# A change to a kernel

A Trainium2 kernel in raw Bass. Each change is traced through the code before it is run; then its result is given, and at the end why.

## The inputs

From the reference program:

~~~python
kernel_name = 'mk_perceiver_d2_seqx_r2_5acb4f'
~~~

The reference program's inputs, by name, type and shape:

~~~text
x: float32 [32, 32, 512]
ctx_1024: float32 [32, 257, 512]
L0_xattn_Wq: float32 [512, 512]
L0_xattn_bq: float32 [512]
L0_xattn_Wk: float32 [512, 512]
L0_xattn_bk: float32 [512]
L0_xattn_Wv: float32 [512, 512]
L0_xattn_bv: float32 [512]
L0_xattn_Wo: float32 [512, 512]
L0_xattn_bo: float32 [512]
L0_attn_Wq: float32 [512, 512]
L0_attn_Wk: float32 [512, 512]
L0_attn_Wv: float32 [512, 512]
L0_attn_gate_w: float32 [512, 512]
L0_attn_gate_b: float32 [512]
L0_attn_p_w: float32 [512, 512]
L0_attn_p_b: float32 [512]
L0_attn_out_w: float32 [512, 512]
L0_attn_out_b: float32 [512]
L0_attn_clock_w: float32 [512, 16]
L0_attn_clock_b: float32 [16]
L0_attn_ln1_g: float32 [512]
L0_attn_ln1_b: float32 [512]
L0_attn_ln2_g: float32 [512]
L0_attn_ln2_b: float32 [512]
L0_attn_mlp_w1: float32 [512, 2048]
L0_attn_mlp_b1: float32 [2048]
L0_attn_mlp_w2: float32 [2048, 512]
L0_attn_mlp_b2: float32 [512]
L0_ffn_Wg: float32 [512, 2048]
L0_ffn_bg: float32 [2048]
L0_ffn_Wu: float32 [512, 2048]
L0_ffn_bu: float32 [2048]
L0_ffn_Wd: float32 [2048, 512]
L0_ffn_bd: float32 [512]
L0_ffn_Wq: float32 [512, 512]
L0_ffn_keys: float32 [4, 64, 2, 64]
L0_ffn_down_embed: float32 [2048, 512]
L0_ffn_up_embed: float32 [2048, 512]
L1_xattn_ln_g: float32 [512]
L1_xattn_ln_b: float32 [512]
L1_xattn_Wq: float32 [512, 1024]
L1_xattn_Wkv: float32 [512, 2048]
L1_xattn_Wm: float32 [512, 1024]
L1_xattn_Wo: float32 [1024, 512]
L1_xattn_bo: float32 [512]
L1_attn_A: float32 [128]
L1_attn_Wb: float32 [512, 128]
L1_attn_bb: float32 [128]
L1_attn_Wc: float32 [128, 512]
L1_attn_bc: float32 [512]
L1_attn_Wd: float32 [512, 512]
L1_attn_bd: float32 [512]
L1_attn_Wdelta: float32 [512, 128]
L1_attn_bdelta: float32 [128]
L1_ffn_fast_b: float32 [16, 16]
L1_ffn_w_fc: float32 [2048, 512]
L1_ffn_w_proj: float32 [512, 2048]
L1_ffn_u: float32 [2048, 16]
L1_ffn_v: float32 [16, 512]
L1_ffn_gate: float32 []
~~~

## The kernel

This version passes the check below. Parts that the changes do not touch are left out, as marked.

~~~python
import numpy as np
import concourse.bass as bass
from concourse import mybir
from contextlib import ExitStack
B, L, D = 32, 32, 512
N = B * L
M = 257
KT_ = D // 128
TT = N // 128
C2 = N // 512
F = 2048
NQ = F // 512
TOPK = int(2 * np.log(L))
NKEYS, NEXP, PH = 64, 2048, 4
# ... lines 15 to 20 left out
def constant_tables():
# ... lines 22 to 27 left out
    base = np.where(np.arange(32)[None, :] < 17, np.cos(ang), np.sin(ang))
# ... lines 29 to 61 left out
TABLE_AT, at = {}, 0
# ... lines 63 to 71 left out
COLUMN_AT, at = {}, 0
# ... lines 73 to 76 left out
def perceiver(nc, dram, out):
# ... lines 78 to 83 left out
    with ctx:
        def sb(name, shape, dt=f32):
            return ctx.enter_context(nc.sbuf_tensor(name, shape, dt))
        def sem(name):
            return ctx.enter_context(nc.semaphore(name))
# ... lines 89 to 93 left out
        def col(name, i=0, rows=128):
            a = COLUMN_AT[name] + i
            return cols[0:rows, a:a + 1]
        XT = sb("XT", [128, 4, N])
        small = sb("small", [128, 64])
# ... lines 99 to 104 stand in the diff
            Y = shared("Y", [128, 4, N])
            XN = shared("XN", [128, 4, N])
            H = shared("H", [128, 2, 4, N])
# ... lines 108 to 128 stand in the diff
        tern_up, tern_down = sb("tern_up", [128, 2, 4, 512], f32r), sb("tern_down", [128, 16, 512], f32r)
        def region(spec, base=R, limit=RN):
            got, at = {}, 0
            for name, shape in spec:
                n = int(np.prod(shape))
                ap = base[:, at:at + n]
                if len(shape) == 2:
                    ap = ap.rearrange("p (a b) -> p a b", a=shape[0])
                elif len(shape) == 3:
                    ap = ap.rearrange("p (a b c) -> p a b c", a=shape[0], b=shape[1])
                got[name] = ap
                at += n
            assert at <= limit, (at, limit)
            return got
        banks = [ctx.enter_context(nc.psum_tensor(f"bank{i}", [128, 512], f32)) for i in range(8)]
        act_bank_full, act_bank_free = sem("act_bank_full"), sem("act_bank_free")
        dve_bank_full, dve_bank_free = sem("dve_bank_full"), sem("dve_bank_free")
        slot_full = [sem(f"slot_full{i}") for i in range(6)]
# ... lines 147 to 153 left out
        cx_ready, top_ready, topexp_ready = sem("cx_ready"), sem("top_ready"), sem("topexp_ready")
        w_ready, w_stored, m_loaded, mt_ready, m_zero = (sem("w_ready"), sem("w_stored"), sem("m_loaded"),
                                                         sem("mt_ready"), sem("m_zero"))
        ln_sq, ln_out = sem("ln_sq"), sem("ln_out")
# ... lines 158 to 164 stand in the diff
        class Units:
            def __init__(self, banks):
                self.banks, self.at, self.n = banks, {}, 0
            def new(self, key):
# ... lines 169 to 172 left out
        UA, UV = Units(banks[0:4]), Units(banks[4:8])
        loads, slot_of, load_no, uses = [], {}, {}, [0] * 6
        turn = [0]
        def plan(name, src, slots=None):
            if slots is None:
                s = turn[0] % 6
                turn[0] += 1
            else:
                s = slots
            uses[s] += 1
            slot_of[name], load_no[name] = s, uses[s]
            loads.append((name, s, src))
        def rows4(w, r0=0, c0=0, nc_=512):
            return dram[w][r0:r0 + 512, c0:c0 + nc_].rearrange("(k p) n -> p k n", p=128)
        for n_, w in (("aq", "L0_xattn_Wq"), ("ak", "L0_xattn_Wk"), ("av", "L0_xattn_Wv"), ("ao", "L0_xattn_Wo"),
# ... lines 188 to 211 stand in the diff
        for cc in range(NCH):
            for w, src, off in (("dq", "L1_xattn_Wq", 0), ("dk", "L1_xattn_Wkv", 0), ("dv", "L1_xattn_Wkv", INNER)):
                for h in range(2):
                    plan((w, cc, h), rows4(src, 0, off + 512 * h), h)
            for h in range(2):
                plan(("dw", cc, h), rows4("L1_xattn_Wo", 512 * h), h)
        E_FIRST = len(loads)
        turn[0] = 0
        plan("edb", dram["L1_delta_b"].rearrange("(k p) n -> p k n", p=128))
        plan("ed", rows4("L1_attn_Wd"))
        last_loads = [("ff", 0)] + [("fa", j) for j in range(NQ)] + [("fp", 0)]
# ... lines 223 to 228 stand in the diff
        RA = region([("m", (TT, 128)), ("mt", (TT, 128)), ("qs", (2, 512)), ("junk", (1, 512)), ("C", (1, 8)), ("cx", (8, 4)),
                     ("st", (8, 6)), ("mv", (8, 2)), ("cr", (1, 32)), ("v8", (1, 8)), ("i8", (1, 8)), ("e8", (1, 8)),
                     ("fi8", (1, 8)),
                     ("eq", (6, 32)), ("w2", (2, 32)), ("bq", (1, 512)), ("bk", (1, 512))])
        xtm, ctm = XN[:, :, :].rearrange("p a b -> p (a b)").rearrange("p (t d) -> p t d", t=8), \
            Y[:, :, :].rearrange("p a b -> p (a b)").rearrange("p (t d) -> p t d", t=8)
        LQ, LK = H[:, 0], H[:, 1]
        RL = region([("sq", (2, 2048)), ("r1", (2, 512)), ("r2", (2, 512))])
        RB = region([("v", (8, 512)), ("ot", (4, N)), ("reset", (1, N)), ("ck", (1, N)), ("p", (8, 512)), ("p2", (1, N)),
# ... lines 238 to 250 stand in the diff
                     base=arena[:, 2:4, :, :].rearrange("p s a b -> p (s a b)"), limit=4096)
        gate_buf, p_buf = [H[:, 1, 0, :], H[:, 1, 3, :]], [H[:, 1, 1, :], RB["p2"][:, 0, :]]
        EE = RC["sim"].rearrange("p t n -> p (t n)").rearrange("p (i n) -> p i n", i=2)
        kt = RD["kt"]
        qbd = [RD["qbd"][:, i].rearrange("p (o c) -> p o c", o=8) for i in range(2)]
        ct = RD["ct"].rearrange("p k (b m) -> p k b m", b=2)[:, :, :, 0:256]
        Q1 = Y[:, 0:2].rearrange("p a b -> p (a b)").rearrange("p (o t) -> p o t", o=8)
# ... lines 258 to 277 left out
        def ch(c):
            return slice(512 * c, 512 * c + 512)
        def cs(cc):
            return slice(CT * cc, CT * cc + CT)
        def tl(t):
            return slice(128 * t, 128 * t + 128)
# ... lines 284 to 286 left out
        def _(pe):
            stage = [0]
            mm = nc.tensor.matmul
# ... lines 290 to 293 left out
            def open_act(key):
                u = UA.new(key)
                if u >= 4:
                    pe.wait_ge(act_bank_free, u - 3)
                return UA.banks[u % 4]
            def open_dve(key):
                u = UV.new(key)
                if u >= 4:
                    pe.wait_ge(dve_bank_free, u - 3)
                return UV.banks[u % 4]
            def on_act(key):
                pe.wait_ge(act_bank_free, UA.at[key] + 1)
            def on_dve(key):
                pe.wait_ge(dve_bank_free, UV.at[key] + 1)
            def weight(name):
                pe.wait_ge(slot_full[slot_of[name]], 16 * load_no[name])
            def free_after_act(name):
                released[name] = (act_bank_full, UA.n)
            def free_after_dve(name):
                released[name] = (dve_bank_full, UV.n)
            def linear(bank, w, cols_, x, xc, more=False):
                for k in range(4):
                    last = mm(bank, w[:, k, cols_], x[:, k, xc], start=(k == 0), stop=(k == 3 and not more))
                return last
# ... lines 318 to 404 left out
            def clock_norms_rotations(o):
# ... lines 406 to 410 left out
                for i, w in enumerate(("bq", "bk")):
                    for c in range(C2):
                        on_act((w, o, c))
                        b = open_dve(("r" + w, o, c))
                        mm(b[:, :], tab("rot"), H[:, 0, i, ch(c)], start=True, stop=True).then_inc(dve_bank_full, 1)
                for i, w in enumerate(("bq", "bk")):
                    for c in range(C2):
                        pe.wait_ge(S["b_sq"], 4 * o + 2 * i + c + 1)
                        b = open_act(("n" + w, o, c))
                        mm(b[:, :], tab("head_ones"), H[:, 0, 2 + i, ch(c)], start=True, stop=True).then_inc(act_bank_full, 1)
            def scores(o):
                pe.wait_ge(S["b_qk"], 2 * (o + 1))
                for hf in range(2):
                    for h in range(4):
# ... lines 425 to 432 left out
                        last.then_inc(act_bank_full, 1)
            def values(o):
                for tt in range(TT):
# ... lines 436 to 443 left out
                    last.then_inc(dve_bank_full, 1)
# ... lines 445 to 456 left out
            on_dve(("pv", 3, TT - 1))
            weight("bo")
            for o in range(4):
                for c in range(C2):
                    b = open_dve(("bo", o, c))
                    linear(b[:, :], W("bo"), tl(o), RB["ot"], ch(c)).then_inc(dve_bank_full, 1)
# ... lines 463 to 511 stand in the diff
                if j >= 1:
                    weight(("cf", j - 1))
                for t in range(TT):
                    if j + 1 < NQ:
                        b = open_act(("ce", j + 1, t))
                        linear(b[:, :], W(("ce", j + 1)), tl(t % 4), Y, ch(t // 4)).then_inc(act_bank_full, 1)
                    if 0 <= j < NQ:
                        pe.wait_ge(S["c_p"], TT * j + t + 1)
                        b = open_dve(("pt", j, t))
                        for e in range(4):
                            last = nc.tensor.transpose(b[:, tl(e)], RC["pj"][:, t % 2, tl(e)], tab("ident"))
                        last.then_inc(dve_bank_full, 1)
                    if j >= 1:
# ... lines 525 to 527 left out
                        linear(b[:, :], W(("cf", j - 1)), tl(t % 4), SJ[(j - 1) % 3], ch(t // 4)).then_inc(dve_bank_full, 1)
# ... lines 529 to 554 left out
            last.then_inc(act_bank_full, 1)
            def memory(pr):
                pe.wait_ge(S["d_clo"], pr + 1)
                for o in range(OT1):
                    b = open_act(("mem", pr, o))
                    for k in range(4):
                        wh, wl = wmh[:, o // 4, k, tl(o % 4)], wml[:, o // 4, k, tl(o % 4)]
# ... lines 562 to 664 left out
            def f_up(j, c):
# ... lines 666 to 669 left out
                for o in range(4):
# ... lines 671 to 674 left out
                    mm(b[:, :], RF["uT"][0:16, 0, 512 * j + 128 * o:512 * j + 128 * o + 128], RF["z2"][0:16, 0, ch(c)],
                       start=False, stop=True).then_inc(act_bank_full, 1)
            def f_down(j, c):
                pe.wait_ge(S["f_wp"], j + 1)
                pe.wait_ge(S["f_lo"], 8 * j + 4 * c + 4)
                for o in range(4):
# ... lines 681 to 685 left out
                    last.then_inc(dve_bank_full, 1)
            for j in range(NQ):
                f_up(j, 0)
                if j == 0:
                    b = open_dve("fps")
                    for i in range(NQ):
# ... lines 692 to 696 left out
                        last.then_inc(S["f_used"] if i < NQ - 1 else dve_bank_full, 1)
# ... lines 698 to 703 left out
        def common(eng, step_sem):
# ... lines 705 to 707 left out
                eng.drain().then_inc(stage_done, 1)
                eng.wait_ge(stage_done, 4 * stage[0])
            def step(ins):
                ins.then_inc(step_sem, 1)
# ... lines 712 to 717 stand in the diff
            fn = nc.scalar.activation
            def unit(key):
                u = UA.at[key]
                act.wait_ge(act_bank_full, u + 1)
                return UA.banks[u % 4]
            def copy_out(dst, src):
                fn(dst, src, ACT.Copy).then_inc(act_bank_free, 1)
            def vrow(key):
                act.wait_ge(dve_bank_free, UV.at[key] + 1)
            def layernorm(l):
                spec = LNS[l]
                for c in range(C2):
                    vrow(("mean", l, c))
                    sq = RL["sq"][:, c].rearrange("p (k n) -> p k n", k=4)
                    fn(sq, spec["dst"][:, :, ch(c)], ACT.Square).then_inc(ln_sq, 1)
                for c in range(C2):
# ... lines 734 to 736 left out
                    if spec["double"]:
                        fn(RL["r2"][:, c, :], b[:, :], ACT.Sqrt, bias=tab("eps2"), scale=1.0 + EPS).then_inc(act_bank_free, 1)
                    else:
                        fn(RL["r2"][:, c, :], b[:, :], ACT.Sqrt, bias=tab("eps")).then_inc(act_bank_free, 1)
                if spec["g"]:
                    for c in range(C2):
                        act.wait_ge(ln_out, 2 * l + c + 1)
                        for k in range(4):
# ... lines 745 to 750 stand in the diff
            for t in range(TT):
                b = unit(("ldk", t))
                copy_out(LK[:, :, tl(t)], b[:, :].rearrange("p (k n) -> p k n", k=4))
            for t in range(TT):
# ... lines 755 to 764 left out
            for o in range(4):
                for c in range(C2):
                    b = unit(("av", o, c))
                    fn(LK[:, o, ch(c)], b[:, :], ACT.Identity, bias=col("L0_xattn_bv", o)).then_inc(act_bank_free, 1)
            end_stage()
            layernorm(0)
            for c in range(C2):
                b = unit(("clock", c))
                fn(RB["ck"][0:16, 0, ch(c)], b[0:16, :], ACT.Identity, bias=col("clock_b", 0, 16)).then_inc(act_bank_free, 1)
            act.wait_ge(act_bank_free, UA.at[("clock", C2 - 1)] + 1)
            def log1pexp(z, t, done):
                step(fn(t, z, ACT.Abs))
                step(fn(t, t, ACT.Exp, scale=-1.0))
                fn(t, t, ACT.Ln, bias=tab("one")[0:z.shape[0], :]).then_inc(done, 1)
# ... lines 779 to 782 left out
            def gates_in(o):
                for w, dst, bias in (("bg", gate_buf, "L0_attn_gate_b"), ("bp", p_buf, "L0_attn_p_b")):
                    for c in range(C2):
                        b = unit((w, o, c))
                        fn(dst[o % 2][:, ch(c)], b[:, :], ACT.Identity, bias=col(bias, o)).then_inc(act_bank_free, 1)
            def factors(o):
                act.wait_ge(act_bank_free, UA.at[("bg", o, C2 - 1)] + 1)
# ... lines 790 to 792 left out
                for i, w in enumerate(("bq", "bk")):
                    for c in range(C2):
                        b = unit((w, o, c))
                        fn(H[:, 0, 2 + i, ch(c)], b[:, :], ACT.Square).then_inc(S["b_sq"], 1)
                        copy_out(H[:, 0, i, ch(c)], b[:, :])
                act.wait_ge(S["b_gcs"], o + 1)
                fn(gate_buf[o % 2], RB["t"][:, 1, :], ACT.Exp).then_inc(S["b_gcp"], 1)
                act.wait_ge(S["b_pdif"], o + 1)
                fn(p_buf[o % 2], p_buf[o % 2], ACT.Exp).then_inc(S["b_pexp"], 1)
                for i, w in enumerate(("bq", "bk")):
                    for c in range(C2):
                        b = unit(("n" + w, o, c))
                        fn(H[:, 0, 2 + i, ch(c)], b[:, :], ACT.Sqrt).then_inc(act_bank_free, 1)
            gates_in(0)
            factors(0)
            for o in range(4):
                if o < 3:
                    gates_in(o + 1)
                for hf in range(2):
                    for h in range(4):
                        b = unit(("s", o, hf, h))
                        fn(RB["p"][:, 4 * hf + h, :], b[:, :], ACT.Exp, scale=32 ** -0.5).then_inc(act_bank_free, 1)
                if o < 3:
# ... lines 816 to 857 stand in the diff
                    b = unit(("ce", j, t))
                    fn(SJ[j % 3][:, t % 4, ch(t // 4)], b[:, :], ACT.Silu).then_inc(act_bank_free, 1)
            end_stage()
            layernorm(3)
            b = unit("m256")
            copy_out(RD["m256"], b[:, 0:256].rearrange("p (o b) -> p o b", o=8))
            def split_high(pr):
                act.wait_ge(S["d_ct"], 16 * (pr + 1))
                if pr:
                    act.wait_ge(act_bank_full, UA.at[("mem", pr - 1, OT1 - 1)] + 1)
                fn(cth[:, :, :, :], ct, ACT.Copy).then_inc(S["d_chi"], 1)
            def memory(pr):
                if pr:
                    act.wait_ge(act_bank_full, UA.at[("sc", 2 * pr - 1, 3)] + 1)
# ... lines 872 to 876 left out
            for h in range(2):
                fn(wmh[:, h], W(("dm", h)), ACT.Copy).then_inc(S["d_whi"], 1)
            split_high(0)
            for cc in range(NCH):
# ... lines 881 to 885 left out
                for pr in range(CB // 2 * cc, CB // 2 * (cc + 1)):
                    for bb in (2 * pr, 2 * pr + 1):
                        if bb >= 2:
                            act.wait_ge(act_bank_full, UA.at[("pvd", bb - 2)] + 1)
                        for blk, n in ((0, 128), (1, 128), (2, 33)):
                            copy_out(RD["vt"][0:n, bb % 2, blk, 512:1024], unit(("vt", bb, blk, 1))[0:n, :])
                        for g in range(4):
# ... lines 893 to 895 left out
                            if bb >= 2:
                                act.wait_ge(dve_bank_full, UV.at[("ptr", bb - 2, g)] + 1)
                            fn(RDa["p"][:, x, :], b[:, 0:289], ACT.Exp, bias=small[:, 16 + x:17 + x], scale=HD1 ** -0.5,
                               accum_out=small[:, 24 + x:25 + x]).then_inc(act_bank_free, 1)
# ... lines 900 to 947 left out
            def f_up(j, c):
                if j:
                    act.wait_ge(dve_bank_full, UV.at[("fp", j - 1, c, 3)] + 1)
                for o in range(4):
# ... lines 952 to 955 left out
                    fn(RF["r"][:, n % 2, :], b[:, :], ACT.Relu, scale=small[:, 40 + 4 * (j % 2) + o:41 + 4 * (j % 2) + o]
                       ).then_inc(act_bank_free, 1)
                    act.wait_ge(act_bank_free, UA.at[("ff", j, c, o)] + 1)
                    fn(Hh[:, o, ch(c)], RF["r"][:, n % 2, :], ACT.Square).then_inc(S["f_hi"], 1)
# ... lines 960 to 969 left out
        def _(dve):
            end_stage, step = common(dve, dve_step)
            v = nc.vector
            def unit(key):
                u = UV.at[key]
                dve.wait_ge(dve_bank_full, u + 1)
                return UV.banks[u % 4]
            def on_act(key):
                dve.wait_ge(act_bank_free, UA.at[key] + 1)
            def stored(key):
                dve.wait_ge(dve_bank_free, UV.at[key] + 1)
            def layernorm(l):
                spec = LNS[l]
                for c in range(C2):
                    b = unit(("mean", l, c))
                    v.tensor_tensor(spec["dst"][:, :, ch(c)], spec["src"][:, :, ch(c)],
                                    b[:, :].unsqueeze(1).to_broadcast([128, 4, 512]), ALU.subtract).then_inc(dve_bank_free, 1)
# ... lines 987 to 997 left out
            def add_to_stream(key, o, c, bias=None):
                b = unit(key)
                x = XT[:, o, ch(c)]
                if bias is None:
# ... lines 1002 to 1007 stand in the diff
            dve.wait_ge(in_xtm, 16)
            for t in range(TT):
                last = v.bn_stats(RA["st"][:, t, :], xtm[:, t, :])
# ... lines 1011 to 1019 left out
            for t in range(TT):
                b = unit(("ldq", t))
                v.tensor_copy(LQ[:, :, tl(t)], b[:, :].rearrange("p (k n) -> p k n", k=4)).then_inc(dve_bank_free, 1)
            for t in range(TT):
                on_act(("qf", t))
                b = unit(("kf", t))
                v.tensor_tensor_reduce(out=RA["qs"][:, t % 2, :], in0=RA["qs"][:, t % 2, :], in1=b[:, :], scale=1.0, scalar=0.0,
                                       op0=ALU.mult, op1=ALU.add, accum_out=RA["C"][:, 0, t:t + 1]).then_inc(dve_bank_free, 1)
            dve.wait_ge(dve_bank_free, UV.at[("kf", TT - 1)] + 1)
# ... lines 1029 to 1034 left out
            dve.wait_ge(dve_bank_free, UV.at["corr"] + 1)
# ... lines 1036 to 1074 left out
            for o in range(4):
# ... lines 1076 to 1089 left out
                dve.wait_ge(dve_bank_free, UV.at[("ck", o, C2 - 1)] + 1)
# ... lines 1091 to 1113 left out
            for o in range(4):
                for c in range(C2):
                    b = unit(("bo", o, c))
                    v.scalar_tensor_tensor(Y[:, o, ch(c)], b[:, :], col("L0_attn_out_b", o), Y[:, o, ch(c)], ALU.add, ALU.add
# ... lines 1118 to 1136 stand in the diff
                step(last)
                for n in range(8):
                    sim = RC["sim"][:, t, 64 * n:64 * n + 64]
                    last = v.max_index(RT["ti"][:, n, :].bitcast(u32), RT["tv"][:, n, :], sim)
                step(last)
                if t >= 2:
                    dve.wait_ge(S["c_dense"], t - 1)
                v.tensor_copy(tf, RT["ti"].bitcast(u32))
                for h in range(PH):
                    last = v.tensor_tensor(RT["cand"][:, h, :].rearrange("p (a b) -> p a b", a=8),
                                           RT["tv"][:, h, :].unsqueeze(2).to_broadcast([128, 8, 8]),
                                           RT["tv"][:, 4 + h, :].unsqueeze(1).to_broadcast([128, 8, 8]), ALU.add)
# ... lines 1149 to 1155 left out
                sel = RT["sel"]
                step(v.tensor_tensor(sel, RT["rep"], RT["cand"], ALU.not_equal))
                v.tensor_tensor(RT["rep"], RT["cand"], RT["t8"][:, :, 0:1].to_broadcast([128, PH, 64]), ALU.subtract)
                v.tensor_tensor(RT["sd"], RC["sim"][:, t, :].rearrange("p (n k) -> p n k", n=8),
                                RT["tv"][:, :, 0:1].to_broadcast([128, 8, 64]), ALU.subtract).then_inc(S["c_topin"], 1)
                v.tensor_reduce(na.rearrange("p h a -> p (h a)"), sel.rearrange("p h (a b) -> p (h a) b", a=8), AX.X, ALU.add)
                step(v.tensor_scalar(RT["ge"], tf[:, 0:4, :], 32.0, None, ALU.is_ge))
                dve.wait_ge(S["c_topexp"], t + 1)
                step(v.tensor_tensor(RT["rep"], RT["rep"], sel, ALU.mult))
                step(v.tensor_reduce(RT["rs"].rearrange("p h a -> p (h a)"), RT["rep"].rearrange("p h (a b) -> p (h a) b", a=8),
                                     AX.X, ALU.add))
                step(v.tensor_reduce(RT["z"][:, 0, :], RT["rs"], AX.X, ALU.add))
                step(v.reciprocal(RT["rz"][:, 0, :], RT["z"][:, 0, :]))
                rz = RT["rz"][:, 0, :].unsqueeze(2)
                step(v.tensor_tensor(RT["rs"], RT["rs"], RT["ge"], ALU.mult))
                step(v.tensor_tensor(RT["rs"], RT["rs"], rz.to_broadcast([128, PH, 8]), ALU.mult))
                v.tensor_reduce(RC["xv"][:, 0, t:t + 1], RT["rs"].rearrange("p h a -> p (h a)"), AX.X, ALU.add)
# ... lines 1173 to 1189 stand in the diff
                n = TT * j + t
                xs = slice(8 * j, 8 * j + 8)
                if n:
                    dve.wait_ge(S["c_p"], n)
                for h in range(PH):
                    T = RC["Tx"][:, t, h, xs].unsqueeze(2).to_broadcast([128, 8, 64])
# ... lines 1196 to 1199 left out
                dve.wait_ge(S["c_ee"], n + 1)
                last = v.tensor_tensor(flat, flat, EE[:, n % 2, :], ALU.mult)
                last.then_inc(S["c_mul"], 1)
                dve.wait_ge(S["c_mul"], n + 1)
                step(v.tensor_tensor(flat[:, 0:1024], flat[:, 0:1024], flat[:, 1024:2048], ALU.add))
                pj = RC["pj"][:, t % 2, :]
                if n >= 2:
                    dve.wait_ge(dve_bank_full, UV.at[("pt", (n - 2) // TT, (n - 2) % TT)] + 1)
# ... lines 1208 to 1211 left out
                last.then_inc(S["c_p"], 1)
# ... lines 1213 to 1227 left out
            dve.wait_ge(act_bank_full, UA.at["m256"] + 1)
            for h in range(2):
                dve.wait_ge(S["d_whi"], h + 1)
                w = W(("dm", h))
                v.tensor_tensor(wml[:, h], w, wmh[:, h].bitcast(f32), ALU.subtract).then_inc(S["d_wlo"], 1)
            def split_low(pr):
                dve.wait_ge(S["d_chi"], pr + 1)
                v.tensor_tensor(ctl[:, :, :, :], ct, cth[:, :, :, :].bitcast(f32), ALU.subtract).then_inc(S["d_clo"], 1)
# ... lines 1236 to 1365 left out
        def _(pool):
# ... lines 1367 to 1372 left out
            for o in range(4):
                for i, w in enumerate(("bq", "bk")):
                    pool.wait_ge(act_bank_free, UA.at[(w, o, C2 - 1)] + 1)
                    pool.wait_ge(dve_bank_full, UV.at[("r" + w, o, C2 - 1)] + 1)
# ... lines 1377 to 1381 left out
            for t in range(TT):
                i = t % 2
                tf, na = RT["tf"][:, i], RT["na"][:, i]
                pool.wait_ge(S["c_fac"], t + 1)
                for ax in range(2):
# ... lines 1387 to 1402 left out
                    step(g.tensor_tensor(eqf[:, 0:4 * m], eqf[:, 0:4 * m], eqf[:, 4 * m:8 * m], ALU.add))
                    step(g.tensor_tensor(eqf[:, 0:2 * m], eqf[:, 0:2 * m], eqf[:, 2 * m:4 * m], ALU.add))
                    d2 = dst.rearrange("p h x -> p (h x)")
# ... lines 1406 to 1411 stand in the diff
                if n >= 2:
                    pool.wait_ge(S["c_mul"], n - 1)
                for h in range(PH):
                    Ex = RC["Ex"][:, t, h, 8 * j:8 * j + 8].unsqueeze(2).to_broadcast([128, 8, 64])
                    Ey = RC["Ey"][:, t, h, :].unsqueeze(1).to_broadcast([128, 8, 64])
                    last = g.tensor_tensor(EE[:, n % 2, 512 * h:512 * h + 512].rearrange("p (x y) -> p x y", x=8), Ex, Ey, ALU.mult)
                last.then_inc(S["c_ee"], 1)
# ... lines 1419 to 1421 left out
            for bb in range(B):
                pr, i, cc, lb = bb // 2, bb % 2, bb // CB, bb % CB
                if lb == 0:
                    pool.wait_ge(act_bank_free, UA.at[("dv", cc, OT1 - 1)] + 1)
                if i == 0 and pr:
                    pool.wait_ge(act_bank_full, UA.at[("sc", 2 * pr - 1, 3)] + 1)
# ... lines 1428 to 1434 left out
                if bb >= 2:
                    pool.wait_ge(act_bank_full, UA.at[("sc", bb - 2, 3)] + 1)
# ... lines 1437 to 1447 left out
        def _(sp):
            slot_last = {}
            def load(i):
                name, s_, src = loads[i]
                if s_ in slot_last:
                    sem_, val = released[slot_last[s_]]
# ... lines 1454 to 1457 left out
                sp.dma_start(dst, src).then_inc(slot_full[s_], 16)
# ... lines 1459 to 1482 left out
            for i in range(6, 9):
                load(i)
            sp.wait_ge(stage_done, 8)
# ... lines 1486 to 1496 stand in the diff
                if pr:
                    sp.wait_ge(S["d_clo"], pr)
                sp.dma_start(RD["ct"], dram["ctxT"].rearrange("(k p) n -> p k n", p=128)[:, :, 514 * pr:514 * pr + 514]
                             ).then_inc(S["d_ct"], 16)
            load(D_FIRST)
            load(D_FIRST + 1)
# ... lines 1503 to 1518 left out
            def load_raw(i):
# ... lines 1520 to 1526 left out
                src = rows4("w_fcT", 0, 512 * j) if kind == "ff" else rows4("w_projT", 512 * j)
                sp.dma_start(raw[i % 2], src).then_inc(raw_full[i % 2], 16)
# ... lines 1529 to 1543 left out
def layouts(inputs):
# ... lines 1545 to 1566 left out
    kb = np.zeros((128, 4, 128), np.float32)
    for part in range(2):
# ... lines 1569 to 1592 left out
~~~

## The check

Each version is built for the chip and then run in the instruction-level simulator with its race detector on. The run must end, and the outputs must be finite and agree with the reference within bounds. A version can fail by a data race, a semaphore race, a deadlock, NaN or inf, wrong values, a read of memory that it has not written, or a refusal by the build. The simulator fills memory that was never written with NaN and refuses most reads of bytes that still belong to an earlier tile.

## Change 1, to the kernel above

~~~diff
--- before.py
+++ after.py
@@ -99,6 +99,7 @@
         f32r = mybir.dt.float32r
         ident_r = sb("ident_r", [128, 128], f32r)
         causal_r = sb("causal_r", [128, 128], f32r)
+        PIECES = 8
         with ExitStack() as until_last:
             def shared(name, shape):
                 return until_last.enter_context(nc.sbuf_tensor(name, shape, f32))
@@ -108,21 +109,30 @@
             arena = shared("arena", [128, 6, 4, 512])
             RN = 17640
             R = shared("R", [128, RN])
+        def over(n):
+            until_last.enter_context(nc.sbuf_tensor(f"skip{len(skips)}", [128, n], f32))
+            skips.append(n)
+        skips = []
         with ExitStack() as until_last:
-            def gap(n):
-                if n:
-                    until_last.enter_context(nc.sbuf_tensor(f"gap{len(gaps)}", [128, n], f32))
-                gaps.append(n)
+            def part(name, shape):
+                return until_last.enter_context(nc.sbuf_tensor(name, shape, f32r))
+            y_low = part("y_low", [128, 4, N])
+            y_high = part("y_high", [128, 4, N])
+            hid_high, hid_low = part("hid_high", [128, 4, N]), part("hid_low", [128, 4, N])
+            over(2 * 2048)
+            piece_high = part("piece_high", [128, PIECES, 4, 128])
+            piece_low = part("piece_low", [128, PIECES, 4, 128])
+            xn_high, xn_low = part("xn_high", [128, 4, N]), part("xn_low", [128, 4, N])
+        with ExitStack() as until_last:
             def shared_r(name, shape):
                 return until_last.enter_context(nc.sbuf_tensor(name, shape, f32r))
-            gaps = []
-            gap(2048)
+            over(2048)
             ctl = shared_r("ctl", [128, 4, 2, 256])
-            gap(4096 + 4096)
+            over(4096 + 4096)
             wmh = shared_r("wmh", [128, 2, 4, 512])
-            gap(4 * 2048)
+            over(4 * 2048)
             wml = shared_r("wml", [128, 2, 4, 512])
-            gap(RN - 2048)
+            over(RN - 2048)
             cth = shared_r("cth", [128, 4, 2, 256])
         Yh, Yl = sb("Yh", [128, 4, N], f32r), sb("Yl", [128, 4, N], f32r)
         Hh, Hl = sb("Hh", [128, 4, N], f32r), sb("Hl", [128, 4, N], f32r)
@@ -158,7 +168,8 @@
         out_stored = sem("out_stored")
         S = {n: sem(n) for n in (
             "b_ckln", "b_clock", "b_gsp", "b_gcs", "b_gcp", "b_pdif", "b_pexp", "b_sq", "b_qk", "b_cos",
-            "c_topin", "c_topexp", "c_p", "c_kb", "c_fac", "c_dense", "c_ee", "c_mul",
+            "c_topin", "c_topexp", "c_p", "c_kb", "c_fac", "c_dense", "c_ee", "c_mul", "c_y",
+            "w_high", "w_low", "x_high", "x_low", "h_high", "h_low",
             "d_self", "d_qbd", "d_max", "d_ct", "d_chi", "d_clo", "d_whi", "d_wlo", "d_ct256", "d_probn",
             "e_a", "e_sp", "e_cum", "e_shift", "e_exp", "e_hh", "f_abs", "f_wp", "f_wf", "f_yhi",
             "f_ylo", "f_used", "f_hi", "f_q", "f_lo")}
@@ -188,24 +199,37 @@
                       ("bv", "L0_attn_Wv"), ("bq", "L0_attn_Wq"), ("bk", "L0_attn_Wk"), ("bg", "L0_attn_gate_w"),
                       ("bp", "L0_attn_p_w"), ("bo", "L0_attn_out_w")):
             plan(n_, rows4(w))
-        def quarters(up, down):
-            for j in range(NQ):
-                up(j)
-                if j:
-                    down(j - 1)
-            down(NQ - 1)
-        quarters(lambda j: plan(("b1", j), rows4("L0_attn_mlp_w1", 0, 512 * j)),
-                 lambda j: plan(("b2", j), rows4("L0_attn_mlp_w2", 512 * j)))
-        plan("cq", rows4("L0_ffn_Wq"))
-        def plan_gu(j):
-            plan(("cg", j), rows4("L0_ffn_Wg", 0, 512 * j))
-            plan(("cu", j), rows4("L0_ffn_Wu", 0, 512 * j))
-        quarters(plan_gu, lambda j: plan(("cd", j), rows4("L0_ffn_Wd", 512 * j)))
+        pieces, piece_no = [], {}
+        def plan_split(name, src):
+            plan(name, src, turn[0] % 2)
+            turn[0] += 1
+        def add_piece(name, o):
+            piece_no[(name, o)] = len(pieces)
+            pieces.append((name, o))
+        turn[0] = 0
+        for j in range(NQ):
+            for name, src in ((("b1", j), rows4("L0_attn_mlp_w1", 0, 512 * j)), (("b2", j), rows4("L0_attn_mlp_w2", 512 * j))):
+                plan_split(name, src)
+                for o in range(4):
+                    add_piece(name, o)
+        plan_split("cq", rows4("L0_ffn_Wq"))
+        for o in range(4):
+            add_piece("cq", o)
+        for j in range(NQ):
+            plan_split(("cg", j), rows4("L0_ffn_Wg", 0, 512 * j))
+            plan_split(("cu", j), rows4("L0_ffn_Wu", 0, 512 * j))
+            plan_split(("cd", j), rows4("L0_ffn_Wd", 512 * j))
+            for o in range(4):
+                add_piece(("cg", j), o)
+                add_piece(("cu", j), o)
+            for o in range(4):
+                add_piece(("cd", j), o)
+        expert_slots = iter([(turn[0] + i) % 2 for i in range(2)] + [2, 3, 4, 5] + [(turn[0] + i) % 2 for i in range(2)])
         for j in range(-1, NQ + 1):
             if j + 1 < NQ:
-                plan(("ce", j + 1), rows4("downT", 0, 512 * j + 512))
+                plan(("ce", j + 1), rows4("downT", 0, 512 * j + 512), next(expert_slots))
             if j >= 1:
-                plan(("cf", j - 1), rows4("L0_ffn_up_embed", 512 * j - 512))
+                plan(("cf", j - 1), rows4("L0_ffn_up_embed", 512 * j - 512), next(expert_slots))
         D_FIRST = len(loads)
         for h in range(2):
             plan(("dm", h), rows4("L1_xattn_Wm", 0, 512 * h), 4 + h)
@@ -223,6 +247,7 @@
         for j in range(1, NQ):
             last_loads += [("ff", j), ("fp", j)]
         raw_no = {name: i for i, name in enumerate(last_loads)}
+        piece_used = {}
         released = {}
         def W(name):
             return arena[:, slot_of[name], :, :]
@@ -238,13 +263,14 @@
                      ("cw", (4, 16)), ("t", (2, N)), ("pm", (1, 32)), ("den", (1, 128))])
         RC = region([("sim", (8, 512)), ("kb", (4, 128)), ("Tx", (8, PH, 32)), ("Ex", (8, PH, 32)), ("Ry", (8, PH, 64)),
                      ("Ey", (8, PH, 64)), ("eq", (1, 2048)), ("s", (4, 512)), ("xv", (1, 8)),
-                     ("pj", (2, 512))])
+                     ("pj", (2, 512)), ("tv", (8, 8)), ("ti", (8, 8)), ("tf", (2, 8, 8)), ("cand", (PH, 64)), ("rep", (PH, 64)),
+                     ("t8", (PH, 8)), ("na", (2, PH, 8)), ("z", (1, 4)), ("rz", (1, 4)), ("ge", (PH, 8)), ("rs", (PH, 8)),
+                     ("sd", (8, 64)), ("sel", (PH, 64))])
+        RT = RC
+        hid_raw = R[:, 16384:16384 + 1024].rearrange("p (i n) -> p i n", i=2)
         XNf = XN[:, :, :].rearrange("p a b -> p (a b)")
         SJ = [H[:, 0], H[:, 1], XN]
         XNf = XN[:, :, :].rearrange("p a b -> p (a b)")
-        RT = region([("tv", (8, 8)), ("ti", (8, 8)), ("tf", (2, 8, 8)), ("cand", (PH, 64)), ("rep", (PH, 64)), ("t8", (PH, 8)),
-                     ("na", (2, PH, 8)), ("z", (1, 4)), ("rz", (1, 4)), ("m0", (1, 4)), ("ge", (PH, 8)),
-                     ("rs", (PH, 8)), ("sd", (8, 64)), ("sel", (PH, 64))], base=XNf, limit=4096)
         RD = region([("kt", (8, 2, 322)), ("vt", (2, 3, 1024)), ("ct", (4, 514)), ("m256", (8, 32)), ("c256", (4, 32)), ("qbd", (2, 512))],
                     limit=RN - 2048)
         RDa = region([("p", (8, 289)), ("pt", (4, 384))],
@@ -463,49 +489,59 @@
             free_after_dve("bo")
             end_stage()
             layernorm(1)
-            def b_up(j):
-                weight(("b1", j))
+            def split_linear(b, name, o, high, low, c):
+                n = piece_no[(name, o)]
+                pe.wait_ge(S["w_low"], n + 1)
+                for k in range(4):
+                    wh, wl = piece_high[:, n % PIECES, k, :], piece_low[:, n % PIECES, k, :]
+                    for i, (w_, x_) in enumerate(((wh, high), (wh, low), (wl, high))):
+                        last = mm(b[:, :], w_, x_[:, k, ch(c)], start=(k == 0 and i == 0), stop=(k == 3 and i == 2))
+                return last
+            def down(name, j, ready, first):
+                for c in range(C2):
+                    pe.wait_ge(ready, first + 8 * j + 7 + c)
+                    for o in range(4):
+                        b = open_dve((name, j, c, o))
+                        split_linear(b, (name, j), o, hid_high, hid_low, c).then_inc(dve_bank_full, 1)
+                        if c == C2 - 1:
+                            piece_used[piece_no[((name, j), o)]] = (dve_bank_full, UV.n)
+            for j in range(NQ):
                 for o in range(4):
                     for c in range(C2):
+                        if j == 0 and o == 0:
+                            pe.wait_ge(S["x_low"], c + 1)
                         b = open_act(("b1", j, o, c))
-                        linear(b[:, :], W(("b1", j)), tl(o), XN, ch(c)).then_inc(act_bank_full, 1)
-                free_after_act(("b1", j))
-            def down(name, j, ready):
-                weight((name, j))
-                ready(j)
-                for o in range(4):
-                    for c in range(C2):
-                        b = open_dve((name, j, o, c))
-                        linear(b[:, :], W((name, j)), tl(o), H[:, j % 2], ch(c)).then_inc(dve_bank_full, 1)
-                free_after_dve((name, j))
-            quarters(b_up, lambda j: down("b2", j, lambda j: on_act(("b1", j, 3, C2 - 1))))
+                        split_linear(b, ("b1", j), o, xn_high, xn_low, c).then_inc(act_bank_full, 1)
+                    piece_used[piece_no[(("b1", j), o)]] = (act_bank_full, UA.n)
+                down("b2", j, S["h_low"], 0)
             end_stage()
             layernorm(2)
-            weight("cq")
             for o in range(4):
                 for c in range(C2):
+                    if o == 0:
+                        pe.wait_ge(S["x_low"], C2 + c + 1)
                     b = open_act(("cq", o, c))
-                    linear(b[:, :], W("cq"), tl(o), Y, ch(c)).then_inc(act_bank_full, 1)
-            free_after_act("cq")
+                    split_linear(b, "cq", o, y_high, y_low, c).then_inc(act_bank_full, 1)
+                piece_used[piece_no[("cq", o)]] = (act_bank_full, UA.n)
             on_act(("cq", 3, C2 - 1))
             pe.wait_ge(S["c_kb"], 16)
             for t in range(TT):
                 b = open_act(("sim", t))
                 for j in range(4):
-                    last = mm(b[:, tl(j)], XN[:, j, tl(t)], RC["kb"][:, j, :], start=True, stop=True)
+                    last = mm(b[:, tl(j)], H[:, 0, j, tl(t)], RC["kb"][:, j, :], start=True, stop=True)
                 last.then_inc(act_bank_full, 1)
-            def c_up(j):
-                weight(("cg", j))
-                weight(("cu", j))
+            for j in range(NQ):
                 for o in range(4):
                     for c in range(C2):
                         b = open_act(("cg", j, o, c))
-                        linear(b[:, :], W(("cg", j)), tl(o), Y, ch(c)).then_inc(act_bank_full, 1)
+                        split_linear(b, ("cg", j), o, y_high, y_low, c).then_inc(act_bank_full, 1)
                         b = open_dve(("cu", j, o, c))
-                        linear(b[:, :], W(("cu", j)), tl(o), Y, ch(c)).then_inc(dve_bank_full, 1)
-                free_after_act(("cg", j))
-                free_after_dve(("cu", j))
-            quarters(c_up, lambda j: down("cd", j, lambda j: on_dve(("cu", j, 3, C2 - 1))))
+                        split_linear(b, ("cu", j), o, y_high, y_low, c).then_inc(dve_bank_full, 1)
+                    piece_used[piece_no[(("cg", j), o)]] = (act_bank_full, UA.n)
+                    piece_used[piece_no[(("cu", j), o)]] = (dve_bank_full, UV.n)
+                down("cd", j, S["h_low"], 32)
+            released["pieces"] = (dve_bank_full, UV.n)
+            pe.wait_ge(S["c_y"], C2)
             for j in range(-1, NQ + 1):
                 if j + 1 < NQ:
                     weight(("ce", j + 1))
@@ -712,6 +748,8 @@
                 steps[0] += 1
                 eng.wait_ge(step_sem, steps[0])
             return end_stage, step
+        for name in dict.fromkeys(name for name, _ in pieces):
+            released[name] = (S["w_low"], piece_no[(name, 3)] + 1)
         @block.scalar
         def _(act):
             end_stage, step = common(act, act_step)
@@ -745,6 +783,13 @@
                             x = spec["dst"][:, k, ch(c)]
                             fn(x, x, ACT.Identity, scale=col(spec["g"], k), bias=col(spec["b"], k))
                 end_stage()
+            def split_high(n):
+                if n < len(pieces):
+                    name, o = pieces[n]
+                    if n >= PIECES:
+                        act.wait_ge(*piece_used[n - PIECES])
+                    act.wait_ge(slot_full[slot_of[name]], 16 * load_no[name])
+                    fn(piece_high[:, n % PIECES], W(name)[:, :, tl(o)], ACT.Copy).then_inc(S["w_high"], 1)
             act.wait_ge(in_consts, 32)
             act.wait_ge(a_var, 1)
             fn(small[:, 0:8], RA["mv"][:, :, 1], ACT.Sqrt, bias=tab("eps")).then_inc(a_std, 1)
@@ -816,42 +861,63 @@
                     factors(o + 1)
             end_stage()
             layernorm(1)
-            def b_up(j):
-                if j >= 2:
-                    act.wait_ge(dve_bank_full, UV.at[("b2", j - 2, 3, C2 - 1)] + 1)
+            for n in range(PIECES):
+                split_high(n)
+                if n < C2:
+                    fn(xn_high[:, :, ch(n)], XN[:, :, ch(n)], ACT.Copy).then_inc(S["x_high"], 1)
+            for j in range(NQ):
                 for o in range(4):
                     for c in range(C2):
+                        n = 8 * j + 2 * o + c
                         b = unit(("b1", j, o, c))
-                        fn(H[:, j % 2, o, ch(c)], b[:, :], ACT.Gelu, bias=col("L0_attn_mlp_b1", 4 * j + o)
-                           ).then_inc(act_bank_free, 1)
-            quarters(b_up, lambda j: None)
+                        if n >= 2:
+                            act.wait_ge(S["h_low"], n - 1)
+                        fn(hid_raw[:, n % 2], b[:, :], ACT.Gelu, bias=col("L0_attn_mlp_b1", 4 * j + o)).then_inc(act_bank_free, 1)
+                        act.wait_ge(act_bank_free, UA.at[("b1", j, o, c)] + 1)
+                        fn(hid_high[:, o, ch(c)], hid_raw[:, n % 2], ACT.Copy).then_inc(S["h_high"], 1)
+                    split_high(piece_no[(("b1", j), o)] + PIECES)
+                for o in range(4):
+                    split_high(piece_no[(("b2", j), o)] + PIECES)
             end_stage()
             layernorm(2)
+            for c in range(C2):
+                fn(y_high[:, :, ch(c)], Y[:, :, ch(c)], ACT.Copy).then_inc(S["x_high"], 1)
             for o in range(4):
                 for c in range(C2):
-                    copy_out(XN[:, o, ch(c)], unit(("cq", o, c))[:, :])
+                    copy_out(H[:, 0, o, ch(c)], unit(("cq", o, c))[:, :])
+                split_high(piece_no[("cq", o)] + PIECES)
             for t in range(TT):
                 copy_out(RC["sim"][:, t, :], unit(("sim", t))[:, :])
-            gated = [0]
-            def c_up(j):
+            def hidden_high(u):
+                j, o, c = u // 8, u // 2 % 4, u % 2
+                vrow(("cu", j, o, c))
+                fn(hid_high[:, o, ch(c)], RC["s"][:, u % 4, :], ACT.Copy).then_inc(S["h_high"], 1)
+            for j in range(NQ):
                 for o in range(4):
                     for c in range(C2):
+                        u = 8 * j + 2 * o + c
                         b = unit(("cg", j, o, c))
-                        if gated[0] >= 4:
-                            vrow(gates[gated[0] - 4])
-                        fn(RC["s"][:, gated[0] % 4, :], b[:, :], ACT.Silu, bias=col("L0_ffn_bg", 4 * j + o)
+                        if u >= 4:
+                            act.wait_ge(S["h_low"], 32 + u - 3)
+                        fn(RC["s"][:, u % 4, :], b[:, :], ACT.Silu, bias=col("L0_ffn_bg", 4 * j + o)
                            ).then_inc(act_bank_free, 1)
-                        gated[0] += 1
+                        if 2 * o + c:
+                            hidden_high(u - 1)
                     if o % 2 == 0:
                         act.wait_ge(S["c_topin"], 2 * j + o // 2 + 1)
                         fn(RT["rep"], RT["rep"], ACT.Exp)
                         fn(RT["sd"], RT["sd"], ACT.Exp).then_inc(S["c_topexp"], 1)
-            gates = [("cu", j, o, c) for j in range(NQ) for o in range(4) for c in range(C2)]
-            for j in range(NQ):
-                c_up(j)
+                    if o < 3:
+                        split_high(piece_no[(("cg", j), o)] + PIECES)
+                        split_high(piece_no[(("cu", j), o)] + PIECES)
+                hidden_high(8 * j + 7)
+                split_high(piece_no[(("cg", j), 3)] + PIECES)
+                split_high(piece_no[(("cu", j), 3)] + PIECES)
+                for o in range(4):
+                    split_high(piece_no[(("cd", j), o)] + PIECES)
             for j in range(NQ):
                 if j == 0:
-                    act.wait_ge(dve_bank_full, UV.at[("cd", 3, 3, C2 - 1)] + 1)
+                    act.wait_ge(dve_bank_full, UV.at[("cd", 3, C2 - 1, 3)] + 1)
                 if j >= 3:
                     act.wait_ge(dve_bank_full, UV.at[("cf", j - 3, TT - 1)] + 1)
                 for t in range(TT):
@@ -1002,6 +1068,18 @@
                     v.tensor_tensor(x, b[:, :], x, ALU.add).then_inc(dve_bank_free, 1)
                 else:
                     v.scalar_tensor_tensor(x, b[:, :], bias, x, ALU.add, ALU.add).then_inc(dve_bank_free, 1)
+            def split_low(n):
+                if n < len(pieces):
+                    name, o = pieces[n]
+                    dve.wait_ge(S["w_high"], n + 1)
+                    v.tensor_tensor(piece_low[:, n % PIECES], W(name)[:, :, tl(o)], piece_high[:, n % PIECES].bitcast(f32),
+                                    ALU.subtract).then_inc(S["w_low"], 1)
+            def down(name, bias, j):
+                for c in range(C2):
+                    for o in range(4):
+                        add_to_stream((name, j, c, o), o, c, col(bias, o) if j == 0 else None)
+                        if c == C2 - 1:
+                            split_low(piece_no[((name, j), o)] + PIECES)
             dve.wait_ge(in_consts, 32)
             v.tensor_copy(ident_r[:, :], tab("ident"))
             v.tensor_copy(causal_r[:, :], tab("causal"))
@@ -1118,19 +1196,34 @@
                                            ).then_inc(dve_bank_free, 1)
             end_stage()
             layernorm(1)
+            for n in range(PIECES):
+                split_low(n)
+                if n < C2:
+                    dve.wait_ge(S["x_high"], n + 1)
+                    v.tensor_tensor(xn_low[:, :, ch(n)], XN[:, :, ch(n)], xn_high[:, :, ch(n)].bitcast(f32), ALU.subtract
+                                    ).then_inc(S["x_low"], 1)
             step(v.tensor_tensor(XT[:, :, :], XT[:, :, :], Y[:, :, :], ALU.add))
-            def down(name, bias, j):
+            for j in range(NQ):
                 for o in range(4):
                     for c in range(C2):
-                        add_to_stream((name, j, o, c), o, c, col(bias, o) if j == 0 else None)
-            for j in range(NQ):
+                        n = 8 * j + 2 * o + c
+                        dve.wait_ge(S["h_high"], n + 1)
+                        v.tensor_tensor(hid_low[:, o, ch(c)], hid_raw[:, n % 2], hid_high[:, o, ch(c)].bitcast(f32), ALU.subtract
+                                        ).then_inc(S["h_low"], 1)
+                    split_low(piece_no[(("b1", j), o)] + PIECES)
                 down("b2", "L0_attn_mlp_b2", j)
             end_stage()
             layernorm(2)
+            for c in range(C2):
+                dve.wait_ge(S["x_high"], C2 + c + 1)
+                v.tensor_tensor(y_low[:, :, ch(c)], Y[:, :, ch(c)], y_high[:, :, ch(c)].bitcast(f32), ALU.subtract
+                                ).then_inc(S["x_low"], 1)
+            for o in range(4):
+                split_low(piece_no[("cq", o)] + PIECES)
             def route(t):
                 i = t % 2
                 tf, na = RT["tf"][:, i], RT["na"][:, i]
-                on_act(("sim", TT - 1))
+                on_act(("sim", t))
                 for n in range(8):
                     sim = RC["sim"][:, t, 64 * n:64 * n + 64]
                     last = v.max(RT["tv"][:, n, :], sim)
@@ -1173,17 +1266,30 @@
                 v.tensor_copy(RC["Ey"][:, t], RT["sd"][:, 4:8, :])
                 v.tensor_tensor(RC["Ex"][:, t], RT["sd"][:, 0:4, 0:32], rz.to_broadcast([128, PH, 32]), ALU.mult
                                 ).then_inc(S["c_fac"], 1)
-            def c_up(j):
+            def hidden_low(u):
+                j, o, c = u // 8, u // 2 % 4, u % 2
+                dve.wait_ge(S["h_high"], 32 + u + 1)
+                v.tensor_tensor(hid_low[:, o, ch(c)], RC["s"][:, u % 4, :], hid_high[:, o, ch(c)].bitcast(f32), ALU.subtract
+                                ).then_inc(S["h_low"], 1)
+            for j in range(NQ):
                 for o in range(4):
                     for c in range(C2):
                         u = 8 * j + 2 * o + c
                         on_act(("cg", j, o, c))
                         b = unit(("cu", j, o, c))
-                        v.scalar_tensor_tensor(H[:, j % 2, o, ch(c)], b[:, :], col("L0_ffn_bu", 4 * j + o), RC["s"][:, u % 4, :],
+                        v.scalar_tensor_tensor(RC["s"][:, u % 4, :], b[:, :], col("L0_ffn_bu", 4 * j + o), RC["s"][:, u % 4, :],
                                                ALU.add, ALU.mult).then_inc(dve_bank_free, 1)
+                        if 2 * o + c:
+                            hidden_low(u - 1)
                     if o % 2 == 0:
                         route(2 * j + o // 2)
-            quarters(c_up, lambda j: down("cd", "L0_ffn_bd", j))
+                    if o < 3:
+                        split_low(piece_no[(("cg", j), o)] + PIECES)
+                        split_low(piece_no[(("cu", j), o)] + PIECES)
+                hidden_low(8 * j + 7)
+                split_low(piece_no[(("cg", j), 3)] + PIECES)
+                split_low(piece_no[(("cu", j), 3)] + PIECES)
+                down("cd", "L0_ffn_bd", j)
             tmp = RC["eq"][:, 0, :].rearrange("p (h x y) -> p h x y", h=PH, x=8)
             dve.wait_ge(S["c_dense"], TT)
             def spread(j, t):
@@ -1406,6 +1512,10 @@
                     last = g.tensor_tensor(d2, eqf[:, 0:m], eqf[:, m:2 * m], ALU.add)
                     step(last)
                 g.tensor_scalar(RC["Ry"][:, t], RC["Ry"][:, t], -1.0, 8.0, ALU.mult, ALU.add).then_inc(S["c_dense"], 1)
+            pool.wait_ge(dve_bank_full, UV.at[("cu", NQ - 1, 3, C2 - 1)] + 1)
+            for c in range(C2):
+                g.tensor_tensor(Y[:, :, ch(c)], y_high[:, :, ch(c)].bitcast(f32), y_low[:, :, ch(c)].bitcast(f32), ALU.add
+                                ).then_inc(S["c_y"], 1)
             pool.wait_ge(S["c_fac"], TT)
             for n in range(TT * NQ):
                 j, t = n // TT, n % TT
@@ -1486,11 +1596,13 @@
             sp.dma_start(RB["cw"], dram["L0_attn_clock_w"].rearrange("(k p) n -> p k n", p=128)).then_inc(in_small, 16)
             first_e = [i for i, l_ in enumerate(loads) if l_[0] == ("ce", 0)][0]
             first_c = [i for i, l_ in enumerate(loads) if l_[0] == "cq"][0]
-            for i in range(9, first_c + 1):
+            for i in range(9, first_c + 3):
                 load(i)
             sp.wait_ge(stage_done, 4 * 6)
             sp.dma_start(RC["kb"], dram["key_blocks"]).then_inc(S["c_kb"], 16)
-            for i in range(first_c + 1, D_FIRST):
+            for i in range(first_c + 3, D_FIRST):
+                if loads[i][0] == ("cf", 0):
+                    slot_last.update({s_: "pieces" for s_ in range(2, 6)})
                 load(i)
             per = (E_FIRST - D_FIRST - 2) // NCH
             def load_ct(pr):
~~~

### Trace

1. Hunks in order.
- `PIECES = 8`; `gap` becomes `over`; a new overlay stack places `y_low`, `y_high`, `hid_high`, `hid_low`, `piece_high`, `piece_low`, `xn_high`, `xn_low` (f32r) over Y, XN, H, arena, R.
- Seven semaphores are added: `c_y`, `w_high`, `w_low`, `x_high`, `x_low`, `h_high`, `h_low`.
- Plans: split weights go to slots 0/1 alternately, `pieces` is numbered, and the experts get explicit slots.
- RC absorbs RT (`m0` dropped); `hid_raw` is R[16384:17408].
- PE: three-product `split_linear`, `down` ordered c then o, queries in H[:,0], a `c_y` wait.
- `released` is filled from `w_low`.
- ACT: `split_high`, `hid_raw`/`hid_high`, `hidden_high`.
- DVE: `split_low`, `hid_low`, `hidden_low`, and `route` waits on its own sim.
- Pool: rebuilds Y. SP: different load ranges and a `"pieces"` release.

2. Overlay arithmetic, in floats from the start of Y. Y is 0..4096, XN ..8192, H ..16384, arena ..28672, R ..46312. The surviving `ctl`, `wmh`, `wml` and `cth` offsets agree with this. `y_low` = Y, `y_high` = XN, `hid_high` = H[:,0], `hid_low` = H[:,1]. `over(4096)` skips slots 0 and 1; `piece_high` = slots 2,3; `piece_low` = slots 4,5; `xn_high` = R[0:4096]; `xn_low` = R[4096:8192]. The end is 36864, below 46312. `over` reads the current `until_last`, so its tensors go on the open stack.

3. Does RC fit? The old fields are 4096+512+1024+1024+2048+2048+2048+2048+8+1024 = 15880. The RT fields are 64+64+128+256+256+32+64+4+4+32+32+512+256 = 1704. The sum 17584 is within 17640. `hid_raw` overlaps RC only in the MLP stage, which `end_stage()` closes. Any use of `m0` would be in omitted lines; no printed line has one.

4. Are slots 2..5 free when pieces are first written? The ten earlier loads take slots 0,1,2,3,4,5,0,1,2,3. All are consumed before the stage ending after `bo`, and pieces start after `layernorm(1)`. New loads up to index 20 go to slots 0/1 only. This closes.

5. Load chain. `b1,0` is load 10 (slot 0), `b2,0` is 11 (slot 1), cq is 18 = `first_c` (slot 0), `cg,0` is 19 (slot 1), `cu,0` is 20 (slot 0). Pieces: b 0..31, cq 32..35, cg0/cu0 interleaved 36..43, cd0 44..47, total 84. During b2 of j=3 the lookahead splits 36..39, which need loads 19 and 20 before stage 6 ends. `range(9, first_c + 3)` issues both before `sp.wait_ge(stage_done, 24)`. Load 20 waits for `w_low` 36; piece 35 is split at b1 j=3 o=3, earlier. No cycle.

6. Middle trip: cd0 (slot 1) waits for cg0, `w_low` 43; pieces 40..43 are split in the cq loop. cd0 pieces 44..47 are split after o=0 and o=1. cg1 (slot 0) needs `w_low` 44, cu1 (slot 1) needs 48; both are met before pieces 48, 49 at o=2. The last round: cd3 (slot 0) needs cg3's `w_low` 79, met by the cd2 splits 76..79; its pieces 80..83 are split at o=0,1, and later calls fall out at `n < len(pieces)`.

7. Is a piece overwritten under a reader? `act.wait_ge(*piece_used[n - PIECES])` waits for PE's last matmul on it, and PE had waited `w_low`, so DVE's read is covered. DVE writes `piece_low` only after `w_high` n+1. The slot reload waits `w_low`, which follows ACT's read through `w_high`. ACT waits `slot_full`, and DVE inherits it.

8. MLP hidden. For unit n, `if n >= 2: act.wait_ge(S["h_low"], n - 1)` means unit n-2 was consumed, freeing `hid_raw[n%2]`. The Copy waits for the Gelu through `act_bank_free`. `down` with c=0 waits 8j+7, the count after n=8j+6, the last c=0 unit; c=1 waits 8j+8. Can j+1 overwrite `hid_high` under `down`? ACT's `split_high(piece_no[(("b2", j), 3)] + PIECES)` waits for the final unit's `dve_bank_full`. For j=3, the stage end serves.

9. Deadlock at down: DVE adds c=0 units, then (c=1,o=0), then waits `w_high` for piece+8. ACT has only waited for PE's (c=1,o=0), for which four DVE banks cycle freely. At the start, ACT makes units 0,1, then `split_high(8)`, needing piece 0's matmuls and the load of `("b1", 1)`, which waits for `w_low` 4. It advances.

10. In-place Y: ACT writes `y_high` over XN, dead since stage 5; DVE waits `x_high` 3 and 4, then writes `y_low` over Y element for element. PE waits `x_low` 3, 4. `sim` reads H[:,0] after `on_act(("cq", 3, C2 - 1))`. `hid_high` reuses H[:,0] only after ACT consumed all eight sim units. The kb DMA into R[4096:4608] waits six stages, past layernorm(2)'s scratch.

11. Gated hidden. The multiply writes `s[u%4]` in place; ACT's `hidden_high(u-1)` waits its `dve_bank_free`; DVE's `hidden_low(u-1)` waits `h_high` 32+u, so the same-engine read-after-write, which the Trainium skill's VectorE page says needs a semaphore, is ordered. Silu u waits `h_low` 32+u-3, the count after unit u-4. For u=8 that is unit 4, done after multiply 5. At o even, ACT waits `c_topin` after `hidden_high(u-1)`, and DVE needs only that before `route`. No cycle. `hidden_high(8j+7)` precedes the cd splits.

12. Is `route(t)` waiting only `sim t` safe? RT no longer lies over XN, and it reads only `sim[:, t]`.

13. Pool rebuild: it waits for the last cu unit, the last reader of `y_high`/`y_low`. The cg matmuls precede it; the Trainium skill's TensorE page says matmuls complete in program order. PE then waits `c_y` 2 before `ce`. XN as `SJ[2]` is written after ce units that followed `c_y`. Both operands are SBUF, legal for GpSimd.

14. Expert slots: turn is 21, giving 1,0,2,3,4,5,1,0 to ce0,ce1,cf0,ce2,cf1,ce3,cf2,cf3. `slot_last.update` at cf0 makes slots 2..5 wait for `released["pieces"]`, the last cd unit. ce0 waits cu3, ce1 waits cd3, their real predecessors. `H[:,0]` as `SJ[0]` waits the renamed last unit `("cd", 3, C2 - 1, 3)`, the last in c-then-o order.

15. Rebinding: `split_high`/`split_low` are redefined later in the same functions, after the last use of the first ones. Stream adds on XT repeat a place after eight units, with PE's bank waits between. The values: high·high + high·low + low·high drops only low·low, as the `memory` code's operand pairs suggest; top-k near-ties are the sole numeric exposure.

16. No ordering, space or value fault is found. The riskiest access is `hid_high` rewritten for j+1, closed by the `piece_used` wait of the last down piece; after it comes the reuse of slots 2..5, closed by `"pieces"`. What remains is omitted lines (old keys, `m0`) and routing precision. The forecast is a pass.

Verdict before the run: it passes the check (chance of passing: 83 in 100).

### Result

The version failed with a data race.

~~~text
RaceCondition: Single-core race (core 0)
READ(piece_high) without proper synchronization with prior op WRITE(arena) that updates slot_full2 to 48, but this READ only waited on slot_full2 >= 32. The prior op is SDMA packets on HWDGE queue of SP (qSPDynamicHW) engines 0,1,2,3,4,5,6,7,8,9,10,11,12,13,14,15 (#50 on engine 0).
Prior Instruction I-18506 :  SP DMACopy wait:S[act_bank_full]>=124 out=[dt.float32@arena_set+4096:[[12288, 128], [512, 4], [1, 512]]] in=[dt.float32@in_downT_set+1024:[[2048, 128], [262144, 4], [1, 512]]] queue=qSPDynamicHW mode=Copy oob_is_err=True cce_op=AluOpType.bypass single_packet=False ant_dge_precooked=True  update:S[slot_full2]+=16
Current Instruction I-3652 :  PE Matmult wait:S[w_low]>=81 out=[dt.float32@bank7_set:[[512, 128], [1, 512]]] in=[dt.float32r@hid_high_set:[[4096, 128], [1, 512]], dt.float32r@piece_high_set:[[4096, 128], [1, 128]]] start_tensor_calc=True stop_tensor_calc=False tile_size=(128, 128) tile_position=(0, 0) 
~~~

## Trying a fix

The prior op is an SP load into `arena_set+4096`, slot 2, from `in_downT_set+1024`, which is `("ce", 2)`. It sets `slot_full2` to 48 and waits only for `act_bank_full` 124, likely the release of `bp`, slot 2's load before it. The current op is PE reading `piece_high` after `w_low` 81, so piece 80, the first of `("cd", 3)`. At j=1 the plan loop adds `("ce", 2)` before `("cf", 0)`, so the slots 2, 3, 4, 5 go to ce2, cf0, ce3, cf1. The added line `if loads[i][0] == ("cf", 0):` therefore installs `"pieces"` one load late; it also overwrites slot 2's new entry. Step 14 misorders the loads. A repair must make slot 2's load wait for the last down unit. Moving the trigger to `("ce", 2)` does this and keeps the slots as planned.

~~~diff
--- before.py
+++ after.py
@@ -1602,5 +1602,5 @@
             sp.dma_start(RC["kb"], dram["key_blocks"]).then_inc(S["c_kb"], 16)
             for i in range(first_c + 3, D_FIRST):
-                if loads[i][0] == ("cf", 0):
+                if loads[i][0] == ("ce", 2):
                     slot_last.update({s_: "pieces" for s_ in range(2, 6)})
                 load(i)
~~~

All four loads into slots 2 to 5 now follow the last cd3 unit, whose `dve_bank_full` count comes after every read of the pieces. The new wait cannot deadlock: PE needs only ce0 and ce1 before ce2, both loaded earlier into slots 1 and 0, and cd3 needs none of the experts. The run had reached piece 80, so what remains untested is the Y rebuild, the expert stage and the final values. Chance of passing: 85 in 100.

The patched version passed the check.

The pass confirms that the trigger one load late was the fault: with `("ce", 2)`, slots 2 to 5 are reloaded only after the last cd3 unit, though the patched version was not run on a chip. The patch cures the fault. It gives up the overlap of ce2's load with the down products, which was the race. That ce2's own `slot_last` entry was overwritten rests on left-out lines of `load`.

## Why change 1 failed

The load of ce2 carried only its wait for `act_bank_full` 124, and the down products count in `dve_bank_full`. SP issues in order, so ce2 also stands behind the wait for `w_low` 84 that ce1's load into slot 0 takes from cd3. A wait for `w_low` orders a load behind the split: its reads of the raw weight and its writes of the pieces. It does not order the load behind PE's reads of those pieces. Pieces 80 to 83 lie in `piece_high[:, 0:4]`, which is all of slot 2, so it is free only once PE has finished the last cd unit.

Before the change, slots 2..5 held only raw weights up to the end of the expert loads, and each load waited for the last use of the weight it replaced.

By the code, a chip is exposed too: nothing orders the DMA behind the matmuls, and cd3 could multiply by `downT` data. That corruption was not run.

The trace in hindsight. Step 14 went wrong. It listed the experts as "ce0,ce1,cf0,ce2,cf1,ce3,cf2,cf3" and so accepted cf0 as the load that opens slots 2..5. Unrolling the printed loop for j = -1, 0, 1 gives ce0, ce1, ce2, cf0 and shows ce2 entering slot 2 before the override. The patched version moves the override to that load.

Step 16 repeated the error by naming `"pieces"` as what closes the reuse of slots 2..5. For ce2 it closed nothing.

Step 14's remark that ce0 waits for cu3 and ce1 for cd3 is correct. Those are `w_low` counts, however, and they protect the raw weights in slots 0 and 1, not the split copies that PE still reads. Step 7 found the right guard, `piece_used`, but it covers only replacement by another piece, not by a DMA through `arena`.

To carry over. Where a change lays new buffers over load slots and switches their release at one named load, unroll the planning loop and check that this load is the first into any overlaid slot. A wait that frees the source of a copy does not free the copy.
